# A change to a kernel

A Trainium2 kernel in Tile for eight cores. Each change is traced through the code before it is run; then its result is given, and at the end why.

## The inputs

From the reference program:

~~~python
kernel_name = 'mk_xattn_seq_d2_seqx_r4_8c29da'
~~~

The reference program's inputs, by name, type and shape, before any split over the cores:

~~~text
x: bfloat16 [2, 512, 320]
ctx_768: bfloat16 [2, 1024, 192]
L0_xattn_w_q: bfloat16 [320, 320]
L0_xattn_w_k: bfloat16 [192, 320]
L0_xattn_w_v: bfloat16 [192, 320]
L0_xattn_w_k_dis: bfloat16 [192, 320]
L0_xattn_w_v_dis: bfloat16 [192, 320]
L0_xattn_w_out: bfloat16 [320, 320]
L0_xattn_b_out: bfloat16 [320]
L1_xattn_Wq: bfloat16 [320, 320]
L1_xattn_Wk: bfloat16 [192, 320]
L1_xattn_Wv: bfloat16 [192, 320]
L1_xattn_Wo: bfloat16 [320, 320]
L1_xattn_bo: bfloat16 [320]
~~~

## The kernel

This version passes the check below. Lines that stand in the diff are not repeated here, as marked.

~~~python
import contextlib
import concourse.bass as bass
from concourse import mybir
from concourse.kernels.custom_comms.operand import get_peer_info
from concourse.libnrt import PhysicalAddress, logical_to_physical_core_id
BF = mybir.dt.bfloat16
F32 = mybir.dt.float32
ALU = mybir.AluOpType
ACT = mybir.ActivationFunctionType
# ... lines 10 to 17 stand in the diff
        "ctx_768": ("core_a", None, None),
    }
def kernel(tc, ins, outs):
    nc = tc.nc
    out = outs[0]
    x, ctx = ins["x"], ins["ctx_768"]
    ctx0 = ctx[0, :, :]
    with (
        tc.tile_pool(name="const", bufs=1) as cp,
        tc.tile_pool(name="work", bufs=1) as wp,
        tc.tile_pool(name="pt", bufs=14) as ptp,
        tc.manual_schedule(),
        contextlib.ExitStack() as stack,
        contextlib.ExitStack() as kv_done,
    ):
        x_sb = cp.tile([128, 320], BF, name="x_sb")
        tok = cp.tile([128, 192], BF, name="tok")
        wq0 = cp.tile([112, 3, 320], BF, name="wq0")
        wkd = cp.tile([96, 2, 320], BF, name="wkd")
        wk0 = cp.tile([96, 2, 320], BF, name="wk0")
        wvd = cp.tile([96, 2, 320], BF, name="wvd")
        wv0 = cp.tile([96, 2, 320], BF, name="wv0")
        wout = cp.tile([80, 4, 320], BF, name="wout")
        ctx_sb = cp.tile([128, 2, 192], BF, name="ctx_sb")
# ... lines 42 to 48 stand in the diff
        v_sl = [cp.tile([128, 2, 20, 17], BF, name=f"v{d}") for d in range(4)]
        every = cp.tile([128, 8, 320], BF, name="every")
        kbd = cp.tile([80, 4, 2, 48], BF, name="kbd")
        vbd = cp.tile([80, 4, 2, 48], BF, name="vbd")
        def rows(eng, t, w):
            eng.dma_start(out=t[:, 0:2, 0:320], in_=w[0:224, :].rearrange("(c p) e -> p c e", p=112))
            eng.dma_start(out=t[0:96, 2, 0:320], in_=w[224:320, :])
        def dcs(eng, t, w):
# ... lines 57 to 63 stand in the diff
        nc.vector.memset(tok[32:64, :], 0.0)
        nc.vector.memset(b0[:], 0.0)
        nc.scalar.preload_act_table_set("natural_log_exp_and_others")
        quarter = nc.scalar.partition_id() % 4
        nc.sync.dma_start(out=x_sb[:], in_=x[0, :, :])
        nc.gpsimd.dma_start(out=tok[0:32, :], in_=ctx0[0:32, :])
        nc.gpsimd.dma_start(out=tok[32:48, :], in_=ctx0[1008:1024, :])
# ... lines 71 to 76 stand in the diff
        dcs(nc.sync, wvd, ins["L0_xattn_w_v_dis"])
        dcs(nc.sync, wv0, ins["L0_xattn_w_v"])
        nc.sync.dma_start(out=wout[:], in_=ins["L0_xattn_w_out"][:, :].rearrange("(c p) e -> p c e", p=80))
        nc.scalar.dma_start(out=ctx_sb[:], in_=ctx0[bass.ds(quarter * 256, 256), :].rearrange("(p b) c -> p b c", b=2))
        nc.sync.dma_start(out=b0[0:1, :], in_=ins["L0_xattn_b_out"][:].unsqueeze(0))
        nc.sync.dma_start(out=b0[1:2, :], in_=ins["L1_xattn_bo"][:].unsqueeze(0))
        dcs(nc.sync, wk1, ins["L1_xattn_Wk"])
        dcs(nc.sync, wv1, ins["L1_xattn_Wv"])
        rows(nc.sync, wq1, ins["L1_xattn_Wq"])
        mq = cp.tile([128, 8], F32, name="mq")
        nc.gpsimd.memset(mq[:], 1.0)
        nc.gpsimd.affine_select(out=mq[:], in_=mq[:], compare_op=ALU.is_ge, fill=0.0, base=0,
# ... lines 89 to 95 stand in the diff
                                pattern=[[0, 1]], channel_multiplier=1)
        nc.gpsimd.affine_select(out=mpar[:, 0:1], in_=mpar[:, 0:1], compare_op=ALU.is_ge, fill=0.0, base=39,
                                pattern=[[0, 1]], channel_multiplier=-1)
        b16 = cp.tile([96, 6], BF, name="b16")
        nc.gpsimd.memset(b16[:], 2.0)
        nc.gpsimd.memset(b16[:, 2:3], 1.0)
        nc.gpsimd.memset(b16[:, 5:6], 1.0)
        nc.gpsimd.affine_select(out=b16[:], in_=b16[:], compare_op=ALU.is_ge, fill=0.0, base=0,
# ... lines 104 to 112 stand in the diff
        nc.vector.memset(wk1[:, :, 320:384], 0.0)
        nc.vector.memset(wq1[:, :, 320:384], 0.0)
        nc.vector.memset(v_sl[0][:, :, :, 16:17], 1.0)
        def open_exchange():
# ... lines 117 to 142 stand in the diff
            return psX.tile(shape, dt, name="m", tag="m")
        with tc.tile_pool(name="psF", bufs=2, space=PS) as psF, tc.tile_pool(name="psG", bufs=4, space=PS) as psG:
            def fbank(shape, dt=F32):
                return psF.tile(shape, dt, name="f", tag="f")
            def bank(shape, dt=F32):
                return psG.tile(shape, dt, name="g", tag="g")
            junk = mbank([128, 512])
            def warm(n, cols=512):
                for _ in range(n):
                    nc.tensor.matmul(junk[:, 0:cols], lhsT=zero[:, 0:128], rhs=zero[:, 0:cols], start=True, stop=True)
            warm(4)
            for j, (e0, n) in enumerate(EC):
# ... lines 155 to 179 stand in the diff
                    for i, m in enumerate(ms):
                        for c in range(2):
                            nc.tensor.matmul(ps[:, i, ts, :], lhsT=w[:, c, m * 80:(m + 1) * 80],
                                             rhs=tokT[:, c, ts, :], start=c == 0, stop=c == 1)
                return ps
            def spread(eng, bd, hf, ps):
                ms = slice(2 * hf, 2 * hf + 2)
                ps = ps[:].rearrange("p m s t -> p m (s t)")
                if eng is nc.scalar:
                    nc.scalar.copy(bd[0:40, ms, 0, :], ps[0:40])
                    nc.scalar.mul(bd[:, ms, 1, :], ps, mpar[:, 1:2])
# ... lines 191 to 280 stand in the diff
                logical_to_physical_core_id(root + r, arm.node_id_4, trn_type="TRN2"), node_id=arm.node_id_4)
        def send(cc, arm, r, dst, src, sem):
            peer = get_peer_info(arm.pa, pa_of(arm, r))
            cc.remote_dma(dst, src, remote_sem=sem, pid=peer.peer_pid, routing_id=peer.peer_routing_id,
                          dma_engine_mask=peer.peer_dma_mask)
        def arrivals(arm, src, dst):
            return bin(get_peer_info(pa_of(arm, src), pa_of(arm, dst)).peer_dma_mask).count("1")
        def exchange(i):
            sl = (k_sl, v_sl)[i]
            inc = set()
            for arm in tc.SwitchCoreId([ET.Pool], n=128):
                rank = arm.logical % 8
                for d in (1, 2, 3):
                    to = rank // 4 * 4 + (rank + d) % 4
                    send(kv, arm, to, sl[d][:], sl[0][:], kv.sems[3 * i + d - 1])
                    inc.add(arrivals(arm, rank, to))
            (inc,) = inc
# ... lines 298 to 314 stand in the diff
                    nc.tensor.matmul(ps[:], lhsT=ctxT[:, c, b * 128:(b + 1) * 128], rhs=wv1[:, c, :],
                                     start=c == 0, stop=c == 1)
                nc.vector.tensor_copy(v_sl[0][:, b, :, 0:16], ps[:].rearrange("p (h d) -> p h d", d=16))
            res = None
            def residual(part):
                nonlocal res
                if part == 0:
                    res = mbank([128, 320])
# ... lines 323 to 424 stand in the diff
        ):
            def tmp(shape, dt=F32):
                return psB.tile(shape, dt, name="b", tag="b")
            sc = tmp([128, 24, 16])
            for m in range(4):
                nc.tensor.matmul(sc[:, 6 * m:6 * m + 6, :], lhsT=qt[:, m, :], rhs=kbd[:, m, :, :], start=True, stop=True)
            m0 = sp.tile([128, 24], F32, name="m0")
            e0 = sp.tile([128, 24, 16], F32, name="e0")
            pq = sp.tile([128, 24, 16], BF, name="pq")
            gate = sp.tile([128, 8, 3], F32, name="gate")
            nc.vector.memset(gate[:], 0.5)
            nc.vector.memset(gate[:, :, 2:3], 1.0)
            nc.vector.reduce_max(m0[:], sc[:], axis=mybir.AxisListType.X)
            nc.vector.tensor_tensor(e0[:], sc[:], m0[:].unsqueeze(2).broadcast_to([128, 24, 16]), op=ALU.subtract)
            nc.scalar.activation(e0[:], e0[:], ACT.Exp, scale=float(40 ** -0.5))
            nc.vector.reduce_sum(m0[:], e0[:], axis=mybir.AxisListType.X)
            nc.vector.reciprocal(m0[:], m0[:])
            nc.vector.tensor_tensor(m0[:], m0[:], gate[:].rearrange("p h g -> p (h g)"), op=ALU.mult)
            nc.vector.tensor_tensor(pq[:], e0[:], m0[:].unsqueeze(2).broadcast_to([128, 24, 16]), op=ALU.mult)
            p0s = sp.tile([96, 4, 128], BF, name="p0s")
            for m in range(4):
                t = tmp([96, 128], BF)
                nc.tensor.transpose(t[:], pq[:, 6 * m:6 * m + 6, :].rearrange("p g t -> p (g t)"), ident[:])
                nc.vector.tensor_copy(p0s[:, m, :], t[:])
            x1s = sp.tile([112, 3, 128], BF, name="x1s")
            for j, (c0, n) in enumerate(EC):
                t = tmp([112, 128])
                nc.tensor.matmul(t[0:n, :], lhsT=x_sb[:, c0:c0 + n], rhs=ident[:], start=True, stop=False)
                nc.tensor.matmul(t[0:n, :], lhsT=b0[:, c0:c0 + n], rhs=sel0[:], start=False, stop=False)
                for m in range(4):
                    nc.tensor.matmul(t[0:n, :], lhsT=vw[:, m, c0:c0 + n], rhs=p0s[:, m, :], start=False, stop=m == 3)
                nc.vector.tensor_copy(x1s[0:n, j, :], t[0:n, :])
            qs = sp.tile([128, 8, 128], BF, name="qs")
# ... lines 458 to 466 stand in the diff
                    q = tmp([128, 128])
                    for j, (c0, n) in enumerate(EC):
                        nc.tensor.matmul(q[:], lhsT=wq1[0:n, j, h * 16:h * 16 + 128], rhs=x1s[0:n, j, :],
                                         start=j == 0, stop=j == 2)
                    nc.vector.tensor_tensor(qs[:], q[:].unsqueeze(1).broadcast_to([128, 8, 128]),
                                            mq[:].unsqueeze(2).broadcast_to([128, 8, 128]), op=ALU.mult)
                sc = psA.tile([128, 4, 256], F32, name="sc")
                for d in range(4):
                    nc.tensor.matmul(sc[:, d, :], lhsT=qs[:, h % 8, :], rhs=k_sl[d][:, h // 8, :], start=True, stop=True)
                nc.vector.reduce_max(top[:], sc[:].rearrange("p d k -> p (d k)"), axis=mybir.AxisListType.X)
                nc.vector.tensor_scalar(top[:], top[:], -0.25, None, op0=ALU.mult)
                nc.scalar.activation(pr[:].rearrange("p b k -> p (b k)"), sc[:].rearrange("p d k -> p (d k)"), ACT.Exp,
                                     scale=0.25, bias=top[:])
                t = tmp([128, 8, 128], BF)
                for b in range(8):
                    nc.tensor.transpose(t[:, b, :], pr[:, b, :], ident[:])
                nc.vector.tensor_copy(prT[:], t[:])
                for b in range(8):
                    nc.tensor.matmul(o[:, h, :], lhsT=prT[:, b, :], rhs=v_sl[b // 2][:, b % 2, h, :],
# ... lines 486 to 513 stand in the diff
~~~

## The check

Each version is built for the chip and then run in the instruction-level simulator with its race detector on. The run must end, and the outputs must be finite and agree with the reference within bounds. A version can fail by a data race, a semaphore race, a deadlock, NaN or inf, wrong values, a read of memory that it has not written, or a refusal by the build. The simulator fills memory that was never written with NaN and refuses most reads of bytes that still belong to an earlier tile. Tile gives a tile its slot at its first write; tiles of one tag take their slots in the order in which the code first writes them, while other ready work may be reordered; a deadlock over slots is found when the kernel is built.

## Change 1, to the kernel above

~~~diff
--- before.py
+++ after.py
@@ -10,8 +10,8 @@
 ET = mybir.EngineType
 PS = bass.MemoryType.PSUM
 EC = [(0, 112), (112, 112), (224, 96)]
-SHIFT = 32.0
-LOW, HIGH = 1e-18, 1e25
+SHIFT = 48.0
+LOW, HIGH = 1e-33, 1e29
 def input_shard_spec():
     return {
         "x": ("core_a", ("core_b", "hbm"), None),
@@ -42,7 +42,7 @@
         wk1 = cp.tile([96, 2, 384], BF, name="wk1")
         wq1 = cp.tile([112, 3, 384], BF, name="wq1")
         wv1 = cp.tile([96, 2, 320], BF, name="wv1")
-        wo = cp.tile([128, 3, 320], BF, name="wo")
+        wo = cp.tile([128, 2, 2, 320], BF, name="wo")
         b0 = cp.tile([128, 320], BF, name="b0")
         sel0 = cp.tile([128, 128], BF, name="sel0")
         k_sl = [cp.tile([128, 3, 256], BF, name=f"k{d}") for d in range(4)]
@@ -57,7 +57,6 @@
             eng.dma_start(out=t[:, :, 0:320], in_=w[:, :].rearrange("(c p) e -> p c e", p=96))
         zero = cp.tile([128, 512], BF, name="zero")
         ones = cp.tile([128, 128], BF, name="ones")
-        ot = cp.tile([128, 3, 128], BF, name="ot")
         ident = cp.tile([128, 128], BF, name="ident")
         nc.vector.memset(zero[:], 0.0)
         nc.vector.memset(tok[64:128, :], 0.0)
@@ -71,6 +70,7 @@
         nc.gpsimd.memset(ident[:], 1.0)
         nc.gpsimd.affine_select(out=ident[:], in_=ident[:], compare_op=ALU.is_equal, fill=0.0, base=0,
                                 pattern=[[-1, 128]], channel_multiplier=1)
+        nc.gpsimd.memset(ctx_sb[0:1, 0, 0:1], 0.0)
         rows(nc.sync, wq0, ins["L0_xattn_w_q"])
         dcs(nc.sync, wkd, ins["L0_xattn_w_k_dis"])
         dcs(nc.sync, wk0, ins["L0_xattn_w_k"])
@@ -89,7 +89,7 @@
                                 pattern=[[-16, 8]], channel_multiplier=1)
         nc.gpsimd.affine_select(out=mq[:], in_=mq[:], compare_op=ALU.is_ge, fill=0.0, base=15,
                                 pattern=[[16, 8]], channel_multiplier=-1)
-        mqw = cp.tile([128, 8, 128], BF, name="mqw")
+        mqw = cp.tile([128, 8, 64], BF, name="mqw")
         mpar = cp.tile([80, 2], F32, name="mpar")
         nc.gpsimd.memset(mpar[:], 1.0)
         nc.gpsimd.affine_select(out=mpar[:, 1:2], in_=mpar[:, 1:2], compare_op=ALU.is_ge, fill=0.0, base=-40,
@@ -104,9 +104,10 @@
                                 pattern=[[-16, 6]], channel_multiplier=1)
         nc.gpsimd.affine_select(out=b16[:], in_=b16[:], compare_op=ALU.is_ge, fill=0.0, base=15,
                                 pattern=[[16, 6]], channel_multiplier=-1)
-        nc.vector.memset(vbd[:, 2:4, :, :], 0.0)
-        nc.vector.memset(ot[64:128, 0, :], 0.0)
-        nc.vector.memset(wo[64:128, 0, :], 0.0)
+        eps = cp.tile([128, 10, 33], BF, name="eps")
+        nc.vector.memset(eps[:], 0.0)
+        nc.vector.memset(eps[0:1, :, 16:17], 1e-36)
+        nc.vector.memset(wo[:, 1, :, :], 0.0)
         nc.vector.memset(ones[:], 1.0)
         nc.vector.memset(sel0[:], 0.0)
         nc.vector.memset(sel0[0:1, :], 1.0)
@@ -117,26 +118,31 @@
             nonlocal kv
             nc.gpsimd.memset(every[:].rearrange("p r e -> p (r e)").bitcast(F32), 0.0)
             kv = kv_done.enter_context(tc.collective(
-                replica_groups=[list(range(8))], sems=7,
+                replica_groups=[list(range(8))], sems=8,
                 shared_outs=[t[:] for d in (1, 2, 3) for t in (k_sl[d], v_sl[d])] + [every[:]]))
-            w1o = ins["L1_xattn_Wo"]
-            nc.gpsimd.dma_start(out=wo[0:64, 0, :], in_=w1o[0:64, :])
-            nc.gpsimd.dma_start(out=wo[:, 1:3, :], in_=w1o[64:320, :].rearrange("(c p) e -> p c e", p=128))
+            w1o = ins["L1_xattn_Wo"][:, :].rearrange("(r s d) e -> s r d e", s=2, d=16)
+            for par in range(2):
+                nc.gpsimd.dma_start(out=wo[:, 0, par, :], in_=w1o[par, 0:8])
+                nc.gpsimd.dma_start(out=wo[96:128, 1, par, :], in_=w1o[par, 8:10])
         kv = None
         xt = wp.tile([112, 3, 128], BF, name="xt")
         tokT = wp.tile([96, 2, 3, 16], BF, name="tokT")
         qt = wp.tile([80, 4, 128], BF, name="qt")
         e0t = wp.tile([96, 4, 128], BF, name="e0t")
-        r0 = wp.tile([128, 4, 6], BF, name="r0")
-        r16 = wp.tile([128, 4, 6, 16], BF, name="r16")
+        r0 = wp.tile([64, 2, 4, 6], BF, name="r0")
+        r16 = wp.tile([64, 2, 4, 6, 16], BF, name="r16")
         p0 = wp.tile([96, 4, 128], BF, name="p0")
         vw = wp.tile([96, 4, 320], BF, name="vw")
         ctxT = wp.tile([96, 2, 256], BF, name="ctxT")
         x1t = wp.tile([112, 3, 128], BF, name="x1t")
-        qbd = wp.tile([128, 5, 4, 128], BF, name="qbd")
-        def q1_mm(ps, m):
+        qbd = wp.tile([128, 5, 2, 256], BF, name="qbd")
+        q1s = wp.tile([128, 2, 3, 64], BF, name="q1s")
+        tot = wp.tile([128, 4], BF, name="tot")
+        def half(f):
+            return slice(64 * f, 64 * f + 64)
+        def q1_mm(ps, m, f):
             for j, (e0, n) in enumerate(EC):
-                nc.tensor.matmul(ps, lhsT=wq1[0:n, j, m * 128:(m + 1) * 128], rhs=x1t[0:n, j, :],
+                nc.tensor.matmul(ps, lhsT=wq1[0:n, j, m * 128:(m + 1) * 128], rhs=x1t[0:n, j, half(f)],
                                  start=j == 0, stop=j == 2)
         psX = stack.enter_context(tc.tile_pool(name="psX", bufs=2, space=PS))
         def mbank(shape, dt=F32):
@@ -155,25 +161,20 @@
                 xps = bank([112, 128], BF)
                 nc.tensor.transpose(xps[0:n, :], x_sb[:, e0:e0 + n], ident[:])
                 (nc.vector.tensor_copy if j == 1 else nc.scalar.copy)(xt[0:n, j, :], xps[0:n, :])
-            nc.scalar.copy(mqw[:], mq[:].unsqueeze(2).broadcast_to([128, 8, 128]))
+            nc.scalar.copy(mqw[:], mq[:].unsqueeze(2).broadcast_to([128, 8, 64]))
             open_exchange()
             warm(2, 128)
-            qps = [fbank([80, 2, 128]) for _ in range(2)]
-            def q0_mm(j, ms):
+            qps = [None, None]
+            def q0_mm(f, j):
                 n = EC[j][1]
-                for m in ms:
-                    nc.tensor.matmul(qps[m // 2][:, m % 2, :], lhsT=wq0[0:n, j, m * 80:(m + 1) * 80], rhs=xt[0:n, j, :],
-                                     start=j == 0 and m % 2 == 0, stop=j == 2 and m % 2 == 1, skip_group_check=True)
-            q0_mm(0, range(4))
-            q0_mm(1, range(4))
-            tps = bank([96, 2, 128], BF)
-            for c in range(2):
-                nc.tensor.transpose(tps[:, c, :], tok[:, c * 96:(c + 1) * 96], ident[:])
-            nc.vector.tensor_copy(tokT[:], tps[:, :, 0:48].rearrange("p c (s t) -> p c s t", t=16))
-            q0_mm(2, range(4))
-            nc.scalar.copy(qt[:, 0:2, :], qps[0][:])
-            nc.vector.tensor_copy(qt[:, 2:4, :], qps[1][:])
-            del qps
+                if j == 0:
+                    qps[f] = fbank([80, 4, 64])
+                for m in range(4):
+                    nc.tensor.matmul(qps[f][:, m, :], lhsT=wq0[0:n, j, m * 80:(m + 1) * 80], rhs=xt[0:n, j, half(f)],
+                                     start=j == 0 and m == 0, stop=j == 2 and m == 3, skip_group_check=True)
+                if j == 2:
+                    nc.scalar.copy(qt[:, :, half(f)], qps[f][:])
+                    qps[f] = None
             def tok_proj(wdis, wan, ms):
                 ps = bank([80, 2, 3, 16])
                 for w, ts in ((wdis, slice(0, 3, 2)), (wan, slice(1, 2))):
@@ -191,90 +192,131 @@
                 else:
                     eng.tensor_tensor(bd[:, ms, :, :], ps.unsqueeze(2).broadcast_to([80, 2, 2, 48]),
                                       mpar[:].unsqueeze(1).unsqueeze(3).broadcast_to([80, 2, 2, 48]), op=ALU.mult)
+            def s0_part(f, ms, bank=bank):
+                s = bank([96, len(ms), 64])
+                for i, m in enumerate(ms):
+                    nc.tensor.matmul(s[:, i, :], lhsT=kbd[:, m, :, :], rhs=qt[:, m, half(f)], start=True, stop=True)
+                nc.scalar.activation(e0t[:, ms[0]:ms[-1] + 1, half(f)], s[:], ACT.Exp, scale=float(40 ** -0.5))
+            def l_part(f, ms):
+                l = bank([64, len(ms), 6])
+                for i, m in enumerate(ms):
+                    nc.tensor.matmul(l[:, i, :], lhsT=e0t[:, m, half(f)], rhs=b16[:], start=True, stop=True)
+                sl = slice(ms[0], ms[-1] + 1)
+                with nc.allow_low_precision("bf16 softmax normaliser"):
+                    nc.vector.reciprocal(r0[:, f, sl, :], l[:])
+                return lambda: nc.vector.tensor_copy(
+                    r16[:, f, sl, :, :], r0[:, f, sl, :].unsqueeze(3).broadcast_to([64, len(ms), 6, 16]))
+            def rb_part(f, ms, bank):
+                rb = bank([96, len(ms), 64])
+                for i, m in enumerate(ms):
+                    nc.tensor.matmul(rb[:, i, :], lhsT=r16[:, f, m, :, :], rhs=ident[0:64, 0:64], start=True, stop=True)
+                sl = slice(ms[0], ms[-1] + 1)
+                nc.vector.tensor_tensor(p0[:, sl, half(f)], e0t[:, sl, half(f)], rb[:], op=ALU.mult)
+            def k1_chunk(m, bank, eng):
+                ps = bank([128, 256])
+                for c in range(2):
+                    nc.tensor.matmul(ps[:], lhsT=wk1[:, c, m * 128:(m + 1) * 128], rhs=ctxT[:, c, :],
+                                     start=c == 0, stop=c == 1)
+                (eng.copy if eng is nc.scalar else eng.tensor_copy)(k_sl[0][:, m, :], ps[:])
+            def vw_block(m):
+                ps = bank([96, 320])
+                nc.tensor.matmul(ps[:], lhsT=vbd[:, m, :, :], rhs=wout[:, m, :], start=True, stop=True)
+                nc.scalar.copy(vw[:, m, :], ps[:])
+            def x1_mm(ps, f, lhs, rhs, first=False, last=False):
+                for j in (0, 2, 1):
+                    e0, n = EC[j]
+                    nc.tensor.matmul(ps[j][0:n], lhsT=lhs(e0, n), rhs=rhs[:, half(f)], skip_group_check=True,
+                                     start=first and j != 2, stop=last and j != 0)
+            def x1_begin(ps, f):
+                x1_mm(ps, f, lambda e0, n: x_sb[:, e0:e0 + n], ident, first=True)
+                x1_mm(ps, f, lambda e0, n: b0[:, e0:e0 + n], sel0)
+            def x1_add(ps, f, m):
+                x1_mm(ps, f, lambda e0, n: vw[:, m, e0:e0 + n], p0[:, m, :], last=m == 3)
+            q0_mm(0, 0)
+            q0_mm(0, 1)
+            tps = bank([96, 2, 128], BF)
+            for c in range(2):
+                nc.tensor.transpose(tps[:, c, :], tok[:, c * 96:(c + 1) * 96], ident[:])
+            nc.vector.tensor_copy(tokT[:], tps[:, :, 0:48].rearrange("p c (s t) -> p c s t", t=16))
+            q0_mm(0, 2)
+            q0_mm(1, 0)
             spread(nc.vector, kbd, 0, tok_proj(wkd, wk0, (0, 1)))
             spread(nc.vector, kbd, 1, tok_proj(wkd, wk0, (2, 3)))
+            q0_mm(1, 1)
+            s0_part(0, (0, 1))
+            spread(nc.vector, vbd, 0, tok_proj(wvd, wv0, (0, 1)))
+            s0_part(0, (2, 3))
+            q0_mm(1, 2)
+            vps = tok_proj(wvd, wv0, (2, 3))
+            r16_0 = l_part(0, (0, 1))
+            vw_block(0)
+            spread(nc.vector, vbd, 1, vps)
+            del vps
+            r16_0()
+            vw_block(1)
+            r16_1 = l_part(0, (2, 3))
+            r16_1()
             cps = mbank([96, 2, 2, 128], BF)
             for c in range(2):
                 for b in range(2):
                     nc.tensor.transpose(cps[:, c, b, :], ctx_sb[:, b, c * 96:(c + 1) * 96], ident[:])
+            vw_block(2)
+            rb_part(0, (0, 1), bank)
+            xa = [fbank([112, 2, 64]), fbank([112, 64])]
+            xa = [xa[0][:, 0, :], xa[1][:], xa[0][:, 1, :]]
+            x1_begin(xa, 0)
+            vw_block(3)
+            rb_part(0, (2, 3), mbank)
             nc.vector.tensor_copy(ctxT[:], cps[:].rearrange("p c b k -> p c (b k)"))
             del cps
-            def s0_half(hf):
-                s = fbank([96, 2, 128])
-                for i in range(2):
-                    m = 2 * hf + i
-                    nc.tensor.matmul(s[:, i, :], lhsT=kbd[:, m, :, :], rhs=qt[:, m, :], start=True, stop=True)
-                nc.scalar.activation(e0t[:, 2 * hf:2 * hf + 2, :], s[:], ACT.Exp, scale=float(40 ** -0.5))
-            s0_half(0)
-            spread(nc.vector, vbd, 0, tok_proj(wvd, wv0, (0, 1)))
-            s0_half(1)
-            vps = tok_proj(wvd, wv0, (2, 3))
-            def k1_chunks(ms, bank=bank):
-                ps = bank([128, len(ms), 256])
-                for i, m in enumerate(ms):
-                    for c in range(2):
-                        nc.tensor.matmul(ps[:, i, :], lhsT=wk1[:, c, m * 128:(m + 1) * 128], rhs=ctxT[:, c, :],
-                                         start=c == 0, stop=c == 1)
-                return lambda: nc.scalar.copy(k_sl[0][:, ms[0]:ms[0] + len(ms), :], ps[:])
-            def vw_block(m):
-                ps = bank([96, 320])
-                nc.tensor.matmul(ps[:], lhsT=vbd[:, m, :, :], rhs=wout[:, m, :], start=True, stop=True)
-                nc.scalar.copy(vw[:, m, :], ps[:])
-            def l_half(hf):
-                l = bank([128, 2, 6])
-                for i in range(2):
-                    nc.tensor.matmul(l[:, i, :], lhsT=e0t[:, 2 * hf + i, :], rhs=b16[:], start=True, stop=True)
-                with nc.allow_low_precision("bf16 softmax normaliser"):
-                    nc.vector.reciprocal(r0[:, 2 * hf:2 * hf + 2, :], l[:])
-                nc.vector.tensor_copy(r16[:, 2 * hf:2 * hf + 2, :, :],
-                                      r0[:, 2 * hf:2 * hf + 2, :].unsqueeze(3).broadcast_to([128, 2, 6, 16]))
-            def x1_mm(lhs, rhs, first=False, last=False):
-                for j in (0, 2, 1):
-                    e0, n = EC[j]
-                    nc.tensor.matmul(x1ps[1][:] if j == 1 else x1ps[0][0:n, j // 2, :], lhsT=lhs(e0, n), rhs=rhs,
-                                     start=first and j != 2, stop=last and j != 0, skip_group_check=True)
-            def rb_half(hf, bank=bank):
-                rb = bank([96, 2, 128])
-                for i in range(2):
-                    nc.tensor.matmul(rb[:, i, :], lhsT=r16[:, 2 * hf + i, :, :], rhs=ident[:], start=True, stop=True)
-                nc.vector.tensor_tensor(p0[:, 2 * hf:2 * hf + 2, :], e0t[:, 2 * hf:2 * hf + 2, :], rb[:], op=ALU.mult)
-            l_half(0)
-            spread(nc.scalar, vbd, 1, vps)
-            vw_block(0)
-            l_half(1)
-            vw_block(1)
-            x1ps = [fbank([112, 2, 128]), fbank([112, 128])]
-            x1_mm(lambda e0, n: x_sb[:, e0:e0 + n], ident[:], first=True)
-            x1_mm(lambda e0, n: b0[:, e0:e0 + n], sel0[:])
-            rb_half(0)
-            vw_block(2)
-            rb_half(1, mbank)
-            vw_block(3)
-            k1_chunks((0,), mbank)()
+            s0_part(1, range(4))
             for m in range(4):
-                x1_mm(lambda e0, n: vw[:, m, e0:e0 + n], p0[:, m, :], last=m == 3)
-            nc.vector.tensor_copy(x1t[:, 0, :], x1ps[0][:, 0, :])
-            nc.scalar.copy(x1t[:, 1, :], x1ps[1][:])
-            nc.vector.tensor_copy(x1t[0:96, 2, :], x1ps[0][0:96, 1, :])
-            k1_chunks((1,), bank)()
-            k1_chunks((2,), bank)()
-            q1 = [mbank([128, 128]), bank([128, 128]), mbank([128, 2, 128])]
-            q1_mm(q1[0][:], 0)
-            q1_mm(q1[1][:], 0)
-            nc.scalar.mul(qbd[:, 0, 3, :], q1[1][:], mq[:, 3:4])
+                x1_add(xa, 0, m)
+            nc.vector.tensor_copy(x1t[:, 0, 0:64], xa[0])
+            nc.scalar.copy(x1t[:, 1, 0:64], xa[1])
+            nc.vector.tensor_copy(x1t[0:96, 2, 0:64], xa[2][0:96])
+            k1_chunk(0, mbank, nc.scalar)
+            k1_chunk(1, bank, nc.scalar)
+            def spread_q(g, f):
+                hh = g % 2 * 4
+                nc.vector.tensor_tensor(qbd[:, g, f, :].rearrange("p (h q) -> p h q", h=4),
+                                        q1s[:, f, g // 2, :].unsqueeze(1).broadcast_to([128, 4, 64]),
+                                        mqw[:, hh:hh + 4, :], op=ALU.mult)
+            qa = [mbank([128, 64]), bank([128, 64]), mbank([128, 2, 64])]
+            q1_mm(qa[0][:], 0, 0)
+            q1_mm(qa[1][:], 0, 0)
             for m in (1, 2):
-                q1_mm(q1[2][:, m - 1, :], m)
-            nc.vector.tensor_tensor(qbd[:, 0, 0:3, :], q1[0][:].unsqueeze(1).broadcast_to([128, 3, 128]),
-                                    mq[:, 0:3].unsqueeze(2).broadcast_to([128, 3, 128]), op=ALU.mult)
-            def spread_q(g):
-                hh = g % 2 * 4
-                nc.vector.tensor_tensor(qbd[:, g, :, :], q1s[:, g // 2, :].unsqueeze(1).broadcast_to([128, 4, 128]),
-                                        mqw[:, hh:hh + 4, :], op=ALU.mult)
-            q1s = wp.tile([128, 3, 128], BF, name="q1s")
-            nc.vector.tensor_copy(q1s[:, 0, :], q1[0][:])
-            spread_q(1)
-            nc.scalar.copy(q1s[:, 1:3, :], q1[2][:])
-            spread_q(2)
+                q1_mm(qa[2][:, m - 1, :], m, 0)
+            nc.scalar.mul(qbd[:, 0, 0, 192:256], qa[1][:], mq[:, 3:4])
+            nc.vector.tensor_tensor(qbd[:, 0, 0, 0:192].rearrange("p (h q) -> p h q", h=3),
+                                    qa[0][:].unsqueeze(1).broadcast_to([128, 3, 64]),
+                                    mq[:, 0:3].unsqueeze(2).broadcast_to([128, 3, 64]), op=ALU.mult)
+            nc.vector.tensor_copy(q1s[:, 0, 0, :], qa[0][:])
+            nc.vector.tensor_copy(q1s[:, 0, 1:3, :], qa[2][:])
+            del qa
+            spread_q(1, 0)
+            spread_q(2, 0)
+            k1_chunk(2, bank, nc.scalar)
+            l_part(1, range(4))()
+            spread_q(3, 0)
+            spread_q(4, 0)
+            rb_part(1, range(4), bank)
+            xb = bank([112, 3, 64])
+            def x1_mm(ps, f, lhs, rhs, first=False, last=False):
+                for j, (e0, n) in enumerate(EC):
+                    nc.tensor.matmul(ps[0:n, j, :], lhsT=lhs(e0, n), rhs=rhs[:, half(f)], skip_group_check=True,
+                                     start=first and j == 0, stop=last and j == 2)
+            x1_begin(xb, 1)
+            for m in range(4):
+                x1_add(xb, 1, m)
+            nc.vector.tensor_copy(x1t[:, 0:2, 64:128], xb[:, 0:2, :])
+            nc.vector.tensor_copy(x1t[0:96, 2, 64:128], xb[0:96, 2, :])
+            del xb
+        def second_queries():
+            qb = mbank([128, 3, 64])
+            for m in range(3):
+                q1_mm(qb[:, m, :], m, 1)
+            nc.vector.tensor_copy(q1s[:, 1, :, :], qb[:])
         def pa_of(arm, r):
             root = arm.logical - arm.logical % 8
             return PhysicalAddress.from_phys(
@@ -298,17 +340,23 @@
             for d in (1, 2, 3):
                 kv.wait_inc(kv.sems[3 * i + d - 1], inc, acquire=[sl[d][:]])
         exchange(0)
-        tot = wp.tile([128, 2], BF, name="tot")
-        flag = wp.tile([1, 1], mybir.dt.int32, name="flag")
-        def count_safe(c, recip, n):
-            safe = wp.tile([128, n], F32, name=f"safe{c}")
+        flag = wp.tile([1, 2], mybir.dt.int32, name="flag")
+        def count_safe(c, recip, p, n):
+            safe = wp.tile([p, n], F32, name=f"safe{c}")
             nc.vector.tensor_scalar(safe[:], recip, LOW, None, op0=ALU.is_ge)
             with nc.allow_low_precision("a count up to 24"):
                 nc.vector.scalar_tensor_tensor(out=safe[:], in0=recip, scalar=HIGH, in1=safe[:], op0=ALU.is_le,
-                                               op1=ALU.mult, accum_out=tot[:, c:c + 1])
+                                               op1=ALU.mult, accum_out=tot[0:p, c:c + 1])
+        def raise_flag(i, place, cols):
+            for k, c in enumerate(cols):
+                nc.tensor.matmul(place, lhsT=tot[:, c:c + 1], rhs=ones[:, 0:1], start=k == 0, stop=c == cols[-1])
+            nc.vector.tensor_scalar(flag[:, i:i + 1], place, len(cols) // 2 * (24 * 64 + 10 * 128) - 0.5, None,
+                                    op0=ALU.is_lt)
+        mine = wp.tile([128, 320], BF, name="mine")
         with tc.tile_pool(name="psS", bufs=2, space=PS, reuse_waits="tile") as psS:
-            x1h = wp.tile([128, 320], BF, name="x1h")
-            x1l = wp.tile([128, 320], BF, name="x1l")
+            x1r = wp.tile([128, 320], F32, name="x1r")
+            x1h = wp.tile([128, 160], BF, name="x1h")
+            x1l = wp.tile([128, 160], BF, name="x1l")
             def v1_block(b):
                 ps = mbank([128, 320])
                 for c in range(2):
@@ -323,102 +371,126 @@
                 lhs, rhs = ([(ident[:], x_sb[:]), (ones[:], b0[:])] + [(p0[:, m, :], vw[:, m, :]) for m in range(4)])[part]
                 nc.tensor.matmul(res[:], lhsT=lhs, rhs=rhs, start=part == 0, stop=part == 5)
                 if part == 5:
-                    nc.vector.tensor_copy(x1h[:], res[:])
-                    nc.vector.tensor_tensor(x1l[:], res[:], x1h[:], op=ALU.subtract)
+                    nc.vector.tensor_copy(x1r[:], res[:])
+                    nc.vector.tensor_copy(x1h[:], x1r[:, 160:320])
+                    nc.vector.tensor_tensor(x1l[:], x1r[:, 160:320], x1h[:], op=ALU.subtract)
                     res = None
+            def count_l0():
+                nc.vector.memset(tot[64:128, 0:2], 0.0)
+                for f in range(2):
+                    count_safe(f, r0[:, f, :, :].rearrange("p m g -> p (m g)"), 64, 24)
             side = [
-                [lambda: spread_q(3), lambda: spread_q(4)],
+                [second_queries],
+                [lambda g=g: spread_q(g, 1) for g in range(5)],
                 [lambda: v1_block(0)],
                 [lambda: v1_block(1), lambda: exchange(1)],
-                [],
             ] + [[lambda part=part: residual(part)] for part in range(6)]
-            side[3].append(lambda: count_safe(0, r0[:].rearrange("p m g -> p (m g)"), 24))
-            units = ([(g, d, b) for d in (0, 1) for g in range(5) for b in range(2)] +
-                     [(g, d, b) for g in range(5) for d in (2, 3) for b in range(2)])
-            o_bf = wp.tile([128, 20, 16], BF, name="o_bf")
-            rl = wp.tile([128, 20], F32, name="rl")
-            och = [(0, 64), (64, 128), (192, 128)]
+            side[5].append(count_l0)
+            units = ([(f, g, 0) for f in range(2) for g in range(5)] + [(0, g, 1) for g in range(5)] +
+                     [(0, g, d) for g in range(5) for d in (2, 3)] + [(1, g, d) for g in range(5) for d in (1, 2, 3)])
+            sizes = [1, 2, 2, 2, 3] + [3] * 9 + [2, 1]
+            rl = [wp.tile([128, 10], F32, name=f"rl{f}") for f in range(2)]
+            o_bf = [wp.tile([128, 10, 16], BF, name=f"o_bf{f}") for f in range(2)]
+            ot = [wp.tile([128, 2, 128], BF, name=f"ot{f}") for f in range(2)]
             o = None
             post = []
-            def flip(ch):
-                c0, n = och[ch]
-                t = mbank([128, 128], BF)
-                nc.tensor.transpose(t[0:n, :], o_bf[:].rearrange("p h d -> p (h d)")[:, c0:c0 + n], ident[:])
-                nc.vector.tensor_copy(ot[0:n, ch, :], t[0:n, :])
-            def finish_group(g):
-                hs = slice(4 * g, 4 * g + 4)
-                nc.vector.reciprocal(rl[:, hs], o[:, hs, 16])
-                nc.vector.tensor_tensor(o_bf[:, hs, :], o[:, hs, 0:16],
-                                        rl[:, hs].unsqueeze(2).broadcast_to([128, 4, 16]), op=ALU.mult)
-                if g in (0, 2):
-                    post.append(g // 2)
+            def flip(f, ch, t):
+                nc.tensor.matmul(t, lhsT=o_bf[f][:].rearrange("p r d -> p (r d)")[:, 32 * ch:32 * ch + 128],
+                                 rhs=ident[:], start=True, stop=True)
+                nc.vector.tensor_copy(ot[f][:, ch, :], t)
+            def project(f, ch, place, cols, first=False):
+                for par in range(2):
+                    nc.tensor.matmul(place, lhsT=ot[f][:, ch, half(par)], rhs=wo[:, ch, par, cols],
+                                     start=first and par == 0, stop=ch == 1 and par == 1)
+            def finish_first():
+                fin = mbank([128, 512])
+                raise_flag(0, fin[0:1, 400:401], (0, 2))
+                for ch in range(2):
+                    project(0, ch, fin[0:64, 0:320], slice(0, 320), first=ch == 0)
+                nc.vector.tensor_tensor(mine[0:64, :], fin[0:64, 0:320], x1r[0:64, :], op=ALU.add)
+            def finish_group(f, g):
+                rs = slice(2 * g, 2 * g + 2)
+                nc.vector.reciprocal(rl[f][:, rs], o[:, rs, 16])
+                for par in range(2):
+                    nc.vector.tensor_tensor(o_bf[f][half(par), rs, :], o[half(par), rs, 17 * par:17 * par + 16],
+                                            rl[f][half(par), rs].unsqueeze(2).broadcast_to([64, 2, 16]), op=ALU.mult)
+            pend, late = [[], []], []
             def pv(limit):
                 nonlocal o
-                for _ in range(min(limit, len(pend))):
+                f = 0 if 0 in left else 1
+                for _ in range(min(limit, len(pend[f]))):
                     if o is None:
-                        o = mbank([128, 20, 17])
-                    g, d, b, p = pend.pop(0)
-                    for j in range(4):
-                        nc.tensor.matmul(o[:, 4 * g + j, :], lhsT=p[:, j, :], rhs=v_sl[d][:, b, 4 * g + j, :],
-                                         start=(g, d, b, j) == (0, 0, 0, 0), stop=(d, b, j) == (3, 1, 3),
-                                         skip_group_check=True)
-                    if (d, b) == (3, 1):
-                        finish_group(g)
+                        o = mbank([128, 10, 33])
+                        nc.tensor.matmul(o[:], lhsT=sel0[:], rhs=eps[:], start=True, stop=False, skip_group_check=True)
+                    g, d, p = pend[f].pop(0)
+                    for b in range(2):
+                        for r in range(2):
+                            nc.tensor.matmul(
+                                o[:, 2 * g + r, :], lhsT=p[:, b, 128 * r:128 * r + 128],
+                                rhs=v_sl[d][:, b, :, :].rearrange("p h u -> p (h u)")[:, 34 * (2 * g + r):34 * (2 * g + r) + 33],
+                                start=False, stop=(d, b, r) == (3, 1, 1), skip_group_check=True)
+                    left.remove(f)
+                    if d == 3:
+                        finish_group(f, g)
+                        if (f, g) == (0, 4):
+                            o = None
+                            count_safe(2, rl[0][:], 128, 10)
+                            for ch in range(2):
+                                post.append(lambda ch=ch: flip(0, ch, mbank([128, 128])[:]))
+                            post.append(finish_first)
+                        if (f, g) == (1, 3):
+                            post.append(lambda: flip(1, 0, mbank([128, 128])[:]))
                         break
-            sizes = [2] + [3] * 12 + [2]
-            pend, late = [], []
+            left = [f for f, _, _ in units]
             pos = 0
             for t, n in enumerate(sizes):
                 us = units[pos:pos + n]
                 pos += n
-                s = psS.tile([128, 3, 4, 128], F32, name="s", tag="s")
-                for i, (g, d, b) in enumerate(us):
-                    nc.tensor.matmul(s[:, i, :, :], lhsT=k_sl[d][:, g // 2, b * 128:(b + 1) * 128],
-                                     rhs=qbd[:, g, :, :], start=True, stop=True)
-                p = ptp.tile([128, 3, 4, 128], BF, name="p")
-                nc.scalar.activation(p[:, 0:n, :, :], s[:, 0:n, :, :], ACT.Exp, scale=0.25, bias=-SHIFT)
-                while post:
-                    flip(post.pop(0))
+                s = psS.tile([128, 3, 2, 256], F32, name="s", tag="s")
+                for i, (f, g, d) in enumerate(us):
+                    for b in range(2):
+                        nc.tensor.matmul(s[:, i, b, :], lhsT=k_sl[d][:, g // 2, b * 128:(b + 1) * 128],
+                                         rhs=qbd[:, g, f, :], start=True, stop=True)
+                p = ptp.tile([128, 3, 2, 256], BF, name="p")
+                nc.scalar.activation(p[:, 0:n], s[:, 0:n], ACT.Exp, scale=0.25, bias=-SHIFT)
+                if post:
+                    post.pop(0)()
                 if t > 3:
-                    pv(3 if t < 10 else 6)
+                    pv(4 if t < 10 else 6)
                 for f in side[t] if t < len(side) else ():
                     f()
-                pend.extend(late)
-                late = [(g, d, b, p[:, i, :, :]) for i, (g, d, b) in enumerate(us)]
+                for f, *u in late:
+                    pend[f].append(u)
+                late = [(f, g, d, p[:, i, :, :]) for i, (f, g, d) in enumerate(us)]
             fin = [mbank([128, 160]), psS.tile([128, 3, 512], F32, name="fin", tag="s")]
-            fin_out = [fin[0][:], fin[1][:, 0, 0:160]]
-            def fin_mm(i, lhs, w, first=False, last=False):
-                nc.tensor.matmul(fin_out[i], lhsT=lhs, rhs=w[:, 160 * i:160 * i + 160], start=first, stop=last)
-            def fin_begin(i):
-                fin_mm(i, ident[:], x1h, first=True)
-                fin_mm(i, ident[:], x1l)
-                for ch in range(2):
-                    fin_mm(i, ot[:, ch, :], wo[:, ch, :])
+            fin_out = [fin[0][64:128, :], fin[1][64:128, 0, 0:160]]
+            while post:
+                post.pop(0)()
             pv(6)
-            fin_begin(0)
-            pend.extend(late)
-            pv(6)
-            fin_begin(1)
-            while pend:
+            project(1, 0, fin_out[0], slice(0, 160), first=True)
+            for f, *u in late:
+                pend[f].append(u)
+            while pend[1]:
                 pv(6)
-            nc.tensor.matmul(fin[1][:, 1, 0:128], lhsT=o_bf[:, 12:20, :], rhs=ident[:], start=True, stop=True)
-            count_safe(1, rl[:], 20)
-            nc.vector.tensor_copy(ot[:, 2, :], fin[1][:, 1, 0:128])
+            for w, first in ((x1h, True), (x1l, False)):
+                nc.tensor.matmul(fin_out[1], lhsT=ident[:, 64:128], rhs=w[:], start=first, stop=False)
+            project(1, 0, fin_out[1], slice(160, 320))
+            t = fin[1][:, 1, 0:128]
+            nc.tensor.matmul(t, lhsT=o_bf[1][:].rearrange("p r d -> p (r d)")[:, 32:160], rhs=ident[:], start=True, stop=True)
+            count_safe(3, rl[1][:], 128, 10)
+            nc.vector.tensor_copy(ot[1][:, 1, :], t)
             total = psS.tile([128, 3, 512], F32, name="total", tag="s")
-            for c in range(2):
-                nc.tensor.matmul(total[0:1, 0, 0:1], lhsT=tot[:, c:c + 1], rhs=ones[:, 0:1], start=c == 0, stop=c == 1)
-            nc.vector.tensor_scalar(flag[:], total[0:1, 0, 0:1], 44 * 128 - 0.5, None, op0=ALU.is_lt)
+            raise_flag(1, total[0:1, 0, 0:1], (0, 1, 2, 3))
             for i in range(2):
-                fin_mm(i, ot[:, 2, :], wo[:, 2, :], last=True)
-            mine = wp.tile([128, 320], BF, name="mine")
-            nc.vector.tensor_copy(mine[:, 0:160], fin_out[0])
-            nc.scalar.copy(mine[:, 160:320], fin_out[1])
+                project(1, 1, fin_out[i], slice(160 * i, 160 * i + 160))
+            nc.vector.tensor_tensor(mine[64:128, 0:160], fin_out[0], x1r[64:128, 0:160], op=ALU.add)
+            nc.scalar.copy(mine[64:128, 160:320], fin_out[1])
         fixed = wp.tile([128, 320], BF, name="fixed")
-        def flag_on(*engines):
-            return nc.values_load(flag[:], engines=engines, min_val=0, max_val=1,
+        def flag_on(i, *engines):
+            return nc.values_load(flag[:, i:i + 1], engines=engines, min_val=0, max_val=1,
                                   skip_runtime_bounds_check_because="it is the result of a comparison")
         with (
-            tc.If(flag_on(ET.PE, ET.Activation, ET.DVE) != 0),
+            tc.If(flag_on(1, ET.PE, ET.Activation, ET.DVE) != 0),
             tc.tile_pool(name="safe", bufs=1) as sp,
             tc.tile_pool(name="psA", bufs=1, space=PS) as psA,
             tc.tile_pool(name="psB", bufs=2, space=PS) as psB,
@@ -458,9 +530,8 @@
             pr = sp.tile([128, 8, 128], BF, name="pr")
             prT = sp.tile([128, 8, 128], BF, name="prT")
             top = sp.tile([128, 1], F32, name="top")
-            os = sp.tile([128, 20, 16], BF, name="os")
-            ots = sp.tile([128, 3, 128], BF, name="ots")
-            nc.vector.memset(ots[64:128, 0, :], 0.0)
+            os = sp.tile([128, 2, 10, 16], BF, name="os")
+            ots = sp.tile([128, 2, 2, 128], BF, name="ots")
             o = psA.tile([128, 20, 17], F32, name="o")
             for h in range(20):
                 if h % 8 == 0:
@@ -486,28 +557,34 @@
                                      start=h == 0 and b == 0, stop=b == 7, skip_group_check=True)
             rs = sp.tile([128, 20], F32, name="rs")
             nc.vector.reciprocal(rs[:], o[:, :, 16])
-            nc.vector.tensor_tensor(os[:], o[:, :, 0:16], rs[:].unsqueeze(2).broadcast_to([128, 20, 16]), op=ALU.mult)
-            for ch, (c0, n) in enumerate(och):
-                t = tmp([128, 128], BF)
-                nc.tensor.transpose(t[0:n, :], os[:].rearrange("p h d -> p (h d)")[:, c0:c0 + n], ident[:])
-                nc.vector.tensor_copy(ots[0:n, ch, :], t[0:n, :])
+            for par in range(2):
+                nc.vector.tensor_tensor(os[:, par], o[:, par:20:2, 0:16], rs[:, par:20:2].unsqueeze(2).broadcast_to([128, 10, 16]),
+                                        op=ALU.mult)
+                for ch in range(2):
+                    t = tmp([128, 128], BF)
+                    nc.tensor.transpose(t[:], os[:, par].rearrange("p r d -> p (r d)")[:, 32 * ch:32 * ch + 128], ident[:])
+                    nc.vector.tensor_copy(ots[:, ch, par, :], t[:])
             y = tmp([128, 320])
             nc.tensor.matmul(y[:], lhsT=ident[:], rhs=x_sb[:], start=True, stop=False)
             nc.tensor.matmul(y[:], lhsT=ones[:], rhs=b0[:], start=False, stop=False)
             for m in range(4):
                 nc.tensor.matmul(y[:], lhsT=p0s[:, m, :], rhs=vw[:, m, :], start=False, stop=False)
-            for ch in range(3):
-                nc.tensor.matmul(y[:], lhsT=ots[:, ch, :], rhs=wo[:, ch, :], start=False, stop=ch == 2)
+            for ch in range(2):
+                for par in range(2):
+                    nc.tensor.matmul(y[:], lhsT=ots[:, ch, par, :], rhs=wo[:, ch, par, :], start=False, stop=ch + par == 2)
             nc.vector.tensor_copy(fixed[:], y[:])
         out_v = out.rearrange("b (r p) e -> p (b r) e", p=128)
-        for arm in tc.SwitchCoreId([ET.Pool], n=128):
-            rank = arm.logical % 8
-            with tc.If(flag_on(ET.Pool) != 0):
-                nc.gpsimd.tensor_copy(mine[:], fixed[:])
-            if rank == 0:
-                kv.wait_inc(kv.sems[6], sum(arrivals(arm, r, 0) for r in range(1, 8)), acquire=[every[:]])
-            else:
-                send(kv, arm, 0, every[:, rank, :], mine[:], kv.sems[6])
+        for f in range(2):
+            for arm in tc.SwitchCoreId([ET.Pool], n=128):
+                rank = arm.logical % 8
+                with tc.If(flag_on(f, ET.Pool) != 0):
+                    nc.gpsimd.tensor_copy(mine[half(f), :], fixed[half(f), :])
+                if rank == 0:
+                    kv.wait_inc(kv.sems[6 + f], sum(arrivals(arm, r, 0) for r in range(1, 8)), acquire=[every[half(f), :, :]])
+                else:
+                    send(kv, arm, 0, every[half(f), rank, :], mine[half(f), :], kv.sems[6 + f])
+            nc.sync.dma_start(out=out_v[half(f), 0, :], in_=mine[half(f), :])
+            if f == 0:
+                nc.sync.dma_start(out=out_v[half(f), 1:8, :], in_=every[half(f), 1:8, :])
         kv_done.close()
-        nc.sync.dma_start(out=out_v[:, 0, :], in_=mine[:])
-        nc.scalar.dma_start(out=out_v[:, 1:8, :], in_=every[:, 1:8, :])
+        nc.scalar.dma_start(out=out_v[64:128, 1:8, :], in_=every[64:128, 1:8, :])
~~~

### Trace

1. The diff, hunk by hunk.
- Constants: `SHIFT`, `LOW` and `HIGH` change.
- `wo` becomes `[128, 2, 2, 320]` and the old `ot` goes. `mqw` narrows to 64 columns. `eps [128, 10, 33]` is new.
- Collective: 8 semaphores instead of 7. `wo` is loaded by head parity.
- Work tiles: `r0`, `r16`, `qbd` and `q1s` are split into query halves. `tot` gets 4 columns.
- First phase: layer 0 runs as two halves `f`, with tags `f`, `g` and `m`.
- Counting: `flag [1, 2]`, plus `raise_flag`.
- Main loop: units are `(f, g, d)`, with new `sizes`, `pend` of two lists, `left`, `post` of closures, and `ot[f]`, `o_bf[f]`, `rl[f]`.
- Tail: `project`, `fin`, `total`. Fallback: `os` and `ots` by parity.
- Output: two sends, on `kv.sems[6 + f]`.

2. Ranges. `1e-36` lies above the smallest normal bf16 (about 1.2e-38), so the seed survives. `nc.tensor.matmul(o[:], lhsT=sel0[:], rhs=eps[:], start=True` clears the bank's bits and writes eps row 0 into every row, given sel0 rows that are zero beyond the biased ones; eps rows from 1 on are zero anyway. Later `start=False` matmuls add to it, as the Trainium skill states for set bits. The seed closes.

3. V slice. Is column 16 the denominator for both parities? The slice `34 * (2 * g + r)`, 33 wide, gives 16 even-head values, a one, then 16 odd-head values. The last slice ends at 34*9+33 = 339 of 340. `p[:, b, 128 * r:128 * r + 128]` puts the even head's 64 queries on partitions 0-63 and the odd head's on 64-127. `finish_group` takes columns `17 * par` on `half(par)`. This agrees.

4. PSUM sizes. `s` is 3*2*256*4 = 6 KiB, so 3 banks; two slots make 6, and psX's 2 make 8. In the first phase 2+2+4 = 8. `o` is 1320 bytes, one bank. `xa` starts j=0 over 112 partitions (all four quadrants) before j=2 writes without start, so the bits are clear there.

5. Flag counts. Columns (0, 2) hold 24*64 + 10*128 = 2816, and four columns hold 5632; `len(cols) // 2 * (...) - 0.5` matches. Rows 64-127 of columns 0 and 1 are zeroed in `count_l0` at t=5, before any `raise_flag`.

6. `wo` chunks. Chunk 1 uses o_bf columns 32:160, of which only rows 96-127 carry weights; `nc.vector.memset(wo[:, 1, :, :], 0.0)` covers the rest. Chunk 0 uses columns 0:128, which are r = 0..7, that is groups 0 to 3. So `flip(1, 0)` can come only once (1, 3) is finished. The source `w1o[par, 0:8]` is [8, 16, 320] against [128, 320]; the element counts match, and how the builder treats the differing ranks is not shown.

7. Unit positions. There are 40 units and `sizes` sums to 1+2+2+2+3+27+2+1 = 40 over 16 trips. Positions 0-4 are (0,g,0), 5-9 (1,g,0), 10-14 (0,g,1), 15-24 (0,g,2..3), 25-39 (1,g,1..3). Trips: t4 holds 7-9, t5 10-12, t7 16-18, t9 22-24, t13 34-36, t14 37-38, t15 39. A unit of trip t enters `pend` at the end of trip t+1.

8. `pv` by hand. The kept line `break` sits at the indentation of `finish_group(f, g)`, under `if d == 3:`. One call therefore finishes at most one group.
- t4 takes positions 0-3 and t5 takes 4. t6 finds `pend[0]` empty. t7 takes 10-12, t8 takes 13-15.
- t9 takes 16, finishes (0,0), breaks. t10: 17, 18, (0,1). t11: 19, 20, (0,2). t12: 21, 22, (0,3). t13: 23, 24, (0,4).
- Until t13 `0 in left` holds, so no f=1 unit is taken.
- t14 takes 5-9 and 25 (the limit of 6). t15 takes 26, 27 and finishes (1,0).

9. `post`. After t13 it holds flip(0,0), flip(0,1) and `finish_first`. t14 and t15 pop the flips; `while post:` runs `finish_first`. Is (1,3) finished by then? No: only (1,0) is. The next `pv(6)` takes 28-30 and finishes (1,1).

10. The next line is `project(1, 0, fin_out[0], slice(0, 160), first=True)`, which reads `ot[1][:, 0, half(par)]`. Who wrote it? Its only writer is `nc.vector.tensor_copy(ot[f][:, ch, :], t)` in `flip(1, 0, ...)`, appended when (1,3) finishes. That happens later, inside `while pend[1]: pv(6)`, and nothing printed after it pops `post` again. The closure never runs, so chunk 0 of `ot[1]` is never written. The second call, `project(1, 0, fin_out[1], slice(160, 320))`, reads the same bytes. The old memset on `ot` touched another tile, and is removed.

11. Could an early finish rescue it? Without the per-group break, f=0 would end at t11 and (1,3) would end at t15, just before `while post:`. The tail is laid out for that pace, but the printed `break` allows five groups of f=0 only over t9 to t13. The miss holds on every schedule, as it comes from Python order.

12. Slots before that point. `o` and `res` hold both `m` slots from t4 to t9. The next `m` tile is flip(0,0)'s at t14, after `residual(5)` at t9 and after the first `o` ends at t13. Then the second `o` holds one slot while flip(0,1), `finish_first` and `fin[0]` take the other in turn. `p` has 14 slots for 16 trips; t14 reuses t0's, consumed at t4. No slot cycle appears.

13. Output. `kv.sems[6 + f]` gives each half its own semaphore, and `sems=8` covers 6 and 7. Each `wait_inc` acquires its half of `every`; the pair looks consistent.

14. Weighing. The certain fault is the read of `ot[1][:, 0, :]` with no writer. NaN would follow if the read were let through, but the root is memory never written. The shape question of step 6 is only possible. The forecast is a failure by an unwritten read.

Verdict before the run: it reads memory that it has not written, or goes out of bounds (chance of passing: 4 in 100).

### Result

The version read memory that it had not written, or went out of bounds.

~~~text
concourse.bass_interp.WorkerFailure: Worker process crashed during simulation: 1 (exit code 1), 2 (exit code 1), 3 (exit code 1), 4 (exit code 1), 5 (exit code 1), 6 (exit code 1), 7 (exit code 1), 8 (exit code 1)
Worker 1 raised RuntimeError: Attempt to read data for sbuf tensor ot1_850 (id: 63) accessed memory that's uninitialized
(The other workers' errors are in this exception's `raised`, and on stderr.)
~~~

## Trying a fix

Step 10 found this fault: worker 1's `ot1_850` is `ot[1]`, read by `project(1, 0, ...)` before `flip(1, 0, ...)`. Step 8's per-group `break` delays it. Removing that line restores the pace of step 11, without zeroing needed data.

~~~diff
--- before.py
+++ after.py
@@ -441,5 +441,4 @@
                         if (f, g) == (1, 3):
                             post.append(lambda: flip(1, 0, mbank([128, 128])[:]))
-                        break
             left = [f for f, _, _ in units]
             pos = 0
~~~

Half 0 now ends at t11; half 1 finishes group 3 at t15, so `while post:` writes chunk 0 of `ot[1]` before both projections. `pend[0]` is empty after (0, 4), so resetting `o` is safe. The second `o` holds one `m` slot from t12 while flips, `finish_first` and `fin[0]` share the other. A fault hidden in the output exchange, the fallback or the numerics remains the main risk. Chance of passing: 82 in 100.

The patched version passed the check.

The run confirms that without the `break` the check's reads are all of written memory; it was not run on a chip. The patch cures the fault, adding no order. It gives up the cap of one finished group per `pv` call, so one call may finish two groups, as at t9. Another place would be the tail: a drain of `post`, and after it the first `project(1, 0, ...)`, could follow the loop `while pend[1]:`.

## Why change 1 failed

The rule that decides the case is Python order: a closure writes its tile only when it is popped, so it must be queued while a pop of `post` is still to come, and the pop that runs it must precede the tile's first read. Here the queueing depends on how fast `pv` finishes groups.

The earlier kernel has the same `break`, but there group 2 finished at trip 12 and its flip was popped at trip 13, before `fin_begin`.

On a chip. The failing version would be harmed: by the code, the projection would use whatever bytes lie there instead of heads 0 to 15 of the second query half (not run).

The trace in hindsight. Steps 8 to 10 decided it, and they hold. Step 11's counterfactual became the repair: the patched version runs at that pace and passed. The result settles step 6's doubt: the builder accepted the `w1o[par, 0:8]` load, since the run reached the simulator, and that load also stands in the patched version. Step 2 hedged on the `sel0` rows, but their setup is printed: `sel0` is set to zero and then row 0 to one; the verdict did not rest on it.

To carry over. When a loop is resplit and work is deferred through a queue of closures, run the loop by hand to its last trip and check that each closure writing a tile is queued while a pop is still to come and is popped before the tile's first read.
